# A change to a kernel

A Trainium2 kernel in Tile. Each change is traced through the code before it is run; then its result is given, and at the end why.

## The inputs

From the reference program:

~~~python
kernel_name = 'mk_gnn_ffn_d1_gnn_r8_7d8d88'
~~~

The reference program's inputs, by name, type and shape:

~~~text
x: float32 [1250, 512]
src: int32 [40000]
dst: int32 [40000]
L0_gnn_W1: float32 [512, 16]
L0_gnn_b1: float32 [16]
L0_gnn_W2: float32 [16, 512]
L0_gnn_b2: float32 [512]
L0_ffn_Wr: float32 [512, 8]
L0_ffn_br: float32 [8]
L0_ffn_W1: float32 [8, 512, 256]
L0_ffn_b1: float32 [8, 256]
L0_ffn_W2: float32 [8, 256, 512]
L0_ffn_b2: float32 [8, 512]
~~~

## The kernel

This version passes the check below.

~~~python
from contextlib import ExitStack
import concourse.bass as bass
import concourse.tile as tile
from concourse import mybir
from concourse.masks import make_identity
from concourse._compat import with_exitstack
F32 = mybir.dt.float32
F32R = mybir.dt.float32r
BF16 = mybir.dt.bfloat16
F16 = mybir.dt.float16
I32 = mybir.dt.int32
AF = mybir.ActivationFunctionType
ALU = mybir.AluOpType
AX = mybir.AxisListType
PSUM = bass.MemoryType.PSUM
DRAM = bass.MemoryType.DRAM
P = 125
NT = 10
N = P * NT
NCH = 320
BLOCKS = [(0, 128, 8), (128, 128, 12), (256, 64, 4)]
SPANS = [(0, 64, 6, 8), (64, 128, 8, 6), (128, 192, 10, 4), (192, 256, 12, 4), (256, 320, 4, 8)]
G = 16
ROFF = [0, 8, 20]
NREL = 24
PADL = 6
BW = 636
D = 512
KD = D // 128
F = 16
NE = 8
H = 256
EPS = 1e-5
LNC = [(0, 500), (500, 1000), (1000, 1250)]
C_R, C_W, C_M = F, F + NE, F + NE + F + 1
NA = C_M + 1
NS = 17
NS0 = 14
KZ = 65
KB = 32 + NE
NX = NA - C_R
DX = D + 2
NW = D + NX
@with_exitstack
def gnn_ffn_kernel(
    ctx: ExitStack,
    tc: tile.TileContext,
    x: bass.AP,
    xT: bass.AP,
    src: bass.AP,
    dst: bass.AP,
    g_w1: bass.AP,
    g_b1: bass.AP,
    g_w2: bass.AP,
    g_b2: bass.AP,
    f_wr: bass.AP,
    f_br: bass.AP,
    f_w1: bass.AP,
    f_b1: bass.AP,
    f_w2: bass.AP,
    f_b2: bass.AP,
    out: bass.AP,
):
    nc = tc.nc
    V = nc.vector
    A = nc.scalar
    MM = nc.tensor.matmul
    ctx.enter_context(tc.manual_schedule())
    ctx.enter_context(nc.allow_low_precision(reason="whole numbers, exact in their types"))
    const = ctx.enter_context(tc.tile_pool(name="const", bufs=1))
    dram = ctx.enter_context(tc.tile_pool(name="dram", bufs=1, space=DRAM))
    res = ctx.enter_context(tc.tile_pool(name="res", bufs=1))
    ps = ctx.enter_context(tc.tile_pool(name="ps", bufs=1, space=PSUM))
    rp = ctx.enter_context(tc.tile_pool(name="rp", bufs=1))
    build = ExitStack()
    Cp = build.enter_context(tc.tile_pool(name="Cp", bufs=1, side="right"))
    wk = build.enter_context(tc.tile_pool(name="wk", bufs=1, side="right"))
    edges = ExitStack()
    ed = edges.enter_context(tc.tile_pool(name="ed", bufs=1, side="right"))
    first = ExitStack()
    xp = first.enter_context(tc.tile_pool(name="xp", bufs=1))
    wtile = const.tile([128, 512], BF16, name="wtile")
    V.memset(wtile, 0.0)
    act0 = const.tile([128, 1], F32, name="act0")
    V.memset(act0, 1.0)
    A.activation(act0, act0, AF.Sqrt)
    def keep_warm(dest, n):
        for _ in range(n):
            MM(dest, wtile[:, :128], wtile[:, :dest.shape[1]], start=True, stop=True)
    pwarm = ps.tile([128, 512], F32, name="pwarm", tag="A", bufs=3)
    keep_warm(pwarm, 11)
    idx = {}
    for name, a in (("src", src), ("dst", dst)):
        idx[name] = const.tile([128, 3, P], I32, name=f"idx_{name}")
        nc.sync.dma_start(idx[name][:, 0:2, :],
                          a[64 * P:].rearrange("(b q p) -> q b p", b=2, p=P))
        nc.sync.dma_start(idx[name][:, 2, :], a[:128 * P].rearrange("(q p) -> q p", p=P))
    wa = const.tile([128, KD, NA], F32, name="wa")
    w17 = xp.tile([F + 1, D], F32, name="w17", tag="junk")
    nc.sync.dma_start(w17[:F], g_w2)
    nc.sync.dma_start(w17[F:], g_b2[None, :])
    nc.sync.dma_start(wa[:, :, :F], g_w1.rearrange("(k p) f -> p k f", p=128))
    nc.sync.dma_start(wa[:, :, C_R:C_W], f_wr.rearrange("(k p) e -> p k e", p=128))
    xs = res.tile([P, NT, D], F32, name="xs")
    xTs = xp.tile([128, KD, N], F32, name="xTs")
    for name, T0, T1 in (("T", 0, 1), ("x", 0, 1), ("T", 1, 2), ("x", 1, 2), ("T", 2, 3), ("x", 2, 5)):
        if name == "x":
            for p0, p1 in ((0, 112), (112, P)):
                nc.sync.dma_start(
                    xs[p0:p1, 2 * T0:2 * T1, :].rearrange("p (T j) d -> p T (j d)", j=2),
                    x.rearrange("(T p j) d -> p T (j d)", j=2, p=P)[p0:p1, T0:T1])
        else:
            n0, n1 = LNC[T0]
            nc.sync.dma_start(xTs[:, :, n0:n1], xT[:, :, n0:n1])
    w1 = res.tile([128, NE, KD, H], F32, name="w1")
    for e in range(NE):
        nc.sync.dma_start(w1[:, e], f_w1[e].rearrange("(k p) h -> p k h", p=128))
    ident = const.tile([128, 128], F32, name="ident")
    make_identity(nc, ident)
    identb = const.tile([128, 128], BF16, name="identb")
    A.copy(identb, ident)
    iota16 = ed.tile([128, 128, G], BF16, name="iota16")
    nc.gpsimd.iota(iota16, pattern=[[1, 128], [0, G]], base=0, channel_multiplier=0,
                   allow_small_or_imprecise_dtypes=True)
    ones512 = ed.tile([128, 128], F32, name="ones512")
    nc.gpsimd.memset(ones512, 1.0 / D)
    nc.gpsimd.memset(wa[:, :, C_M:], 1.0 / D)
    lim = const.tile([128, 3], F32, name="lim")
    nc.gpsimd.memset(lim[:64, 1:2], 9.0)
    nc.gpsimd.memset(lim[64:, 1:2], 11.0)
    nc.gpsimd.memset(lim[:64, 0:1], 5.0)
    nc.gpsimd.memset(lim[64:, 0:1], 7.0)
    nc.gpsimd.memset(lim[:64, 2:3], 3.0)
    nc.gpsimd.memset(lim[64:, 2:3], 8192.0)
    one = const.tile([128, 1], F32, name="one")
    nc.gpsimd.memset(one, 1.0)
    eps = const.tile([128, 1], F32, name="eps")
    nc.gpsimd.memset(eps, EPS)
    onesb = const.tile([128, 128], BF16, name="onesb")
    nc.gpsimd.memset(onesb, 1.0)
    iota_x = ed.tile([128, BW], F16, name="iota_x")
    nc.gpsimd.iota(iota_x, pattern=[[1, BW]], base=-PADL, channel_multiplier=0,
                   allow_small_or_imprecise_dtypes=True)
    iota_row = const.tile([128, 128], F32, name="iota_row")
    nc.gpsimd.iota(iota_row, pattern=[[1, 128]], base=0, channel_multiplier=0,
                   allow_small_or_imprecise_dtypes=True)
    iota_p = const.tile([128, 1], F32, name="iota_p")
    nc.gpsimd.iota(iota_p, pattern=[[0, 1]], base=0, channel_multiplier=1,
                   allow_small_or_imprecise_dtypes=True)
    iota_pi = const.tile([128, 1], I32, name="iota_pi")
    nc.gpsimd.iota(iota_pi, pattern=[[0, 1]], base=0, channel_multiplier=1)
    ta = const.tile([P, NT], F32, name="ta")
    nc.gpsimd.iota(ta.rearrange("p (T j) -> p T j", j=2), pattern=[[250, 5], [1, 2]], base=1,
                   channel_multiplier=2, allow_small_or_imprecise_dtypes=True)
    iota_s = const.tile([P, NS, NT], F32, name="iota_s")
    nc.gpsimd.iota(iota_s, pattern=[[1, NS], [0, NT]], base=0, channel_multiplier=0,
                   allow_small_or_imprecise_dtypes=True)
    gb1 = const.tile([P, F], F32, name="gb1")
    br = const.tile([P, NE], F32, name="br")
    wraw = xp.tile([KZ, NW], F32, name="wraw")
    fbr = xp.tile([KB, H + D], F32, name="fbr")
    nc.gpsimd.memset(wraw[:, :D], 0.0)
    nc.gpsimd.memset(fbr, 0.0)
    def late_loads():
        nc.sync.dma_start(gb1, g_b1[None, :].to_broadcast([P, F]))
        nc.sync.dma_start(br, f_br[None, :].to_broadcast([P, NE]))
        for i in range(3):
            nc.sync.dma_start(wraw[16 * i:16 * i + 16, :D], g_w2)
        for i in (48, 64):
            nc.sync.dma_start(wraw[i:i + 1, :D], g_b2[None, :])
        for i in (0, 32):
            nc.sync.dma_start(fbr[i:i + NE, :H], f_b1)
            nc.sync.dma_start(fbr[i:i + NE, H:], f_b2)
    isb = rp.tile([KB, 1], F32, name="isb")
    isi = rp.tile([KB, 1], I32, name="isi")
    reset = rp.tile([P, NE, NT], BF16, name="reset")
    reset_e = rp.tile([P, NT, NE], BF16, name="reset_e")
    tri = rp.tile([P, 128], BF16, name="tri")
    ones9 = rp.tile([128, NE + 1], F32, name="ones9")
    nti = rp.tile([128, NE + 1], I32, name="nti")
    wst = rp.tile([KZ, NW], F32R, name="wst")
    fb = rp.tile([KB, H + D], F32R, name="fb")
    z = rp.tile([P, NT, KZ], F32, name="z")
    def small_constants():
        V.tensor_scalar(isi, iota_pi[:KB], 31, None, op0=ALU.bitwise_and)
        V.tensor_scalar(tri, iota_row[:P], iota_p[:P], -1.0, op0=ALU.is_le, op1=ALU.mult)
        V.tensor_copy(isb, isi)
        V.memset(reset, 1.0)
        V.memset(reset_e, 1.0)
        V.memset(ones9, 1.0)
        V.memset(nti, 0)
        V.memset(reset[:, :, 0:1], 0.0)
        V.memset(reset_e[:, :, 0:1], 0.0)
        V.memset(z[:, :, 48:KZ], 0.0)
        V.memset(z[:, :, 48:KZ:16], 1.0)
        V.memset(a2[:, :, F:], 1.0)
    def weights_router():
        pwT = ps.tile([128, KD, KZ], F32, name="pwT", tag="m", bufs=3)
        for k in range(KD):
            nc.tensor.transpose(pwT[:, k, :], wraw[:, k * 128:(k + 1) * 128], ident[:KZ, :KZ])
        wT = xp.tile([128, KD, KZ], F32, name="wT")
        A.copy(wT, pwT)
        pwr = ps.tile([KZ, NX], F32, name="pwr", tag="m", bufs=3)
        for k in range(KD):
            MM(pwr, wT[:, k, :], wa[:, k, C_R:], start=(k == 0), stop=(k == KD - 1))
        A.copy(wraw[:, D:], pwr)
    def weights_parts():
        for w, raw, r0, r1 in ((wst, wraw, 32, 49), (fb, fbr, 32, KB)):
            A.copy(w, raw)
            V.tensor_sub(w[r0:r1], raw[r0:r1], w[r0:r1].bitcast(F32))
    def split_index(pool, i, name):
        half = pool.tile([128, 3, P], I32, name=f"half_{name}", tag=f"t0{name}")
        V.tensor_scalar(half, i, 1, None, op0=ALU.arith_shift_right)
        q = pool.tile([128, 3, P], I32, name=f"q_{name}", tag=f"t1{name}")
        V.tensor_scalar(q, half, 8389.0, None, op0=ALU.mult)
        par = pool.tile([128, 3, P], I32, name=f"par_{name}")
        V.tensor_scalar(par, i, 1, None, op0=ALU.bitwise_and)
        V.tensor_scalar(q, q, 20, None, op0=ALU.arith_shift_right)
        return half, q, par
    def index_lo(pool, half, q, name):
        lo = pool.tile([128, 3, P], BF16, name=f"lo_{name}")
        V.scalar_tensor_tensor(lo, q, -float(P), half, op0=ALU.mult, op1=ALU.add)
        return lo
    def index_hi(pool, q, par, name):
        hi = pool.tile([128, 3, P], BF16, name=f"hi_{name}")
        V.scalar_tensor_tensor(hi, q, 2.0, par, op0=ALU.mult, op1=ALU.add)
        return hi
    def by_edge(pool, v, name, dt):
        p_ = ps.tile([P, NCH], v.dtype, name=f"pe_{name}", tag="m", bufs=3)
        for b in range(3):
            m0, n, _ = BLOCKS[b]
            nc.tensor.transpose(p_[:, m0:m0 + n], v[:n, b, :],
                                (identb if v.dtype == BF16 else ident)[:n, :n])
        v_ = pool.tile([P, NCH], dt, name=f"e_{name}")
        A.copy(v_, p_)
        return v_
    def bc(v, n=F):
        return v[:, :, None].to_broadcast([P, NT, n])
    phc = res.tile([P, NT, NA], F32, name="phc")
    ss = res.tile([P, NT], F32, name="ss")
    a2 = res.tile([P, NT, F + 1], F32, name="a2")
    x1 = res.tile([P, 2, NT], F32, name="x1")
    r1 = res.tile([P, 2, NT], F32, name="r1")
    sc = res.tile([P, NT], F32, name="sc")
    dinv = r1[:, 0]
    dinv2 = res.tile([P, NT], F32, name="dinv2")
    b1d = res.tile([P, NT, F], F32, name="b1d")
    C = [Cp.tile([128, 10 * W, n], BF16, name=f"C{b}") for b, (m0, n, W) in enumerate(BLOCKS)]
    B = [Cp.tile([n, BW], BF16, name=f"B{b}") for b, (m0, n, W) in enumerate(BLOCKS)]
    cnt = [Cp.tile([n, W // 2, 2], BF16, name=f"cnt{b}") for b, (m0, n, W) in enumerate(BLOCKS)]
    flag = wk.tile([1, 1], I32, name="flag")
    half, q, par = split_index(ed, idx["src"], "f")
    lo = index_lo(ed, half, q, "f")
    e_lo = by_edge(ed, lo, "lo", BF16)
    dmin = ed.tile([128, 3], I32, name="dmin")
    V.tensor_reduce(dmin, idx["dst"], axis=AX.X, op=ALU.min)
    dm2 = ed.tile([128, 3], I32, name="dm2")
    V.tensor_scalar(dm2, dmin, 1, None, op0=ALU.arith_shift_right)
    nd20 = ed.tile([128, 3], F32, name="nd20")
    V.tensor_scalar(nd20, dm2, -20.0, None, op0=ALU.mult)
    hi = index_hi(ed, q, par, "f")
    rel10 = ed.tile([128, 3, P], BF16, name="rel10")
    for b in range(3):
        A.activation(rel10[:, b], idx["dst"][:, b], AF.Identity, scale=10.0, bias=nd20[:, b:b + 1])
    small_constants()
    cb = ed.tile([128, 3, P], BF16, name="cb")
    V.tensor_add(cb, rel10, hi)
    pw = ps.tile([128, KD, F + 1], F32, name="pw", tag="m", bufs=3)
    for k in range(KD):
        nc.tensor.transpose(pw[:, k, :], w17[:, k * 128:(k + 1) * 128], ident[:F + 1, :F + 1])
    e_cb = by_edge(ed, cb, "cb", BF16)
    A.copy(wa[:, :, C_W:C_M], pw)
    pc = ps.tile([128, C_M], F32, name="pc", tag="m", bufs=3)
    for k in range(KD):
        MM(pc, ones512, wa[:, k, :C_M], start=(k == 0), stop=(k == KD - 1))
    olo = [ed.tile([P, 128, G], BF16, name=f"olo{i}") for i in range(2)]
    ocb = [ed.tile([P, 120, G], BF16, name=f"ocb{i}") for i in range(2)]
    for i in range(2):
        nc.gpsimd.memset(olo[i][:, P:, :], 0.0)
    nc.gpsimd.memset(C[0][:, 60:80, 0:64], 0.0)
    nc.gpsimd.memset(C[1][:, 100:120, 0:64], 0.0)
    late_loads()
    groups = []
    for m0, m1, W, nb in SPANS:
        b = [i for i, (a, n, _) in enumerate(BLOCKS) if a <= m0 < a + n][0]
        groups += [(g, W, nb, b) for g in range(m0, m1, G)]
    chains = []
    def step(n):
        for _ in range(n):
            while chains:
                c = chains.pop(0)
                try:
                    next(c)
                except StopIteration:
                    continue
                chains.insert(min(2, len(chains)), c)
                break
    def onehots(i, n):
        g, W, nb, b = groups[i]
        V.tensor_tensor(olo[i % 2][:, :P, :], e_lo[:, None, g:g + G].to_broadcast([P, P, G]),
                        iota16[:P, :P, :], op=ALU.is_equal)
        step(n)
        V.tensor_tensor(ocb[i % 2][:, :10 * W, :],
                        e_cb[:, None, g:g + G].to_broadcast([P, 10 * W, G]),
                        iota16[:P, :10 * W, :], op=ALU.is_equal)
        step(n)
    def counts(i, warm=0):
        g, W, nb, b = groups[i]
        for s in range(0, G, nb):
            n = min(nb, G - s)
            pb = ps.tile([128, n, 10 * W], F32, name=f"pb{g}_{s}", tag="A", bufs=3)
            if s == 0:
                keep_warm(pb.rearrange("p c n -> p (c n)"), warm)
            for c in range(n):
                MM(pb[:, c, :], olo[i % 2][:, :, s + c], ocb[i % 2][:, :10 * W, s + c],
                   start=True, stop=True)
            mo = g + s - BLOCKS[b][0]
            A.copy(C[b][:, :10 * W, mo:mo + n], pb.rearrange("p c n -> p n c"))
    xw = wk.tile([NA, N], F32, name="xw")
    phs = {}
    nx0 = ed.tile([P, NT], F32, name="nx0")
    for t in range(0, NT, 2):
        nc.gpsimd.tensor_scalar(nx0[:, t:t + 2], xs[:, t:t + 2, 0], -1.0, None, op0=ALU.mult)
    def ln_w1(i):
        c, k = divmod(i, KD)
        n0, n1 = LNC[c]
        if k == 0:
            phs[c] = ps.tile([NA, 512], F32, name=f"ph{c}", tag="ph")
        MM(phs[c][:, :n1 - n0], wa[:, k, :], xTs[:, k, n0:n1], start=(k == 0), stop=(k == KD - 1))
        if k == KD - 1:
            A.copy(xw[:, n0:n1], phs[c][:, :n1 - n0])
    def ln_turn():
        pt = ps.tile([P, NT, NA], F32, name="pt", tag="pa")
        for t in range(NT):
            nc.tensor.transpose(pt[:, t, :], xw[:, t * P:t * P + P], ident[:NA, :NA])
        A.copy(phc, pt)
    junk = xp.tile([P, D], F32, name="junk", tag="junk")
    def ln_square(t):
        A.activation(junk, xs[:, t, :], AF.Square, bias=nx0[:, t:t + 1], accum_out=ss[:, t:t + 1])
    dm2f = ed.tile([128, 3], F32, name="dm2f")
    def count_rel(b, pcnt):
        m0, n, W = BLOCKS[b]
        ohr = ed.tile([P, W, n], BF16, name=f"ohr{b}", tag=("t0f", "ohr", "t1f")[b])
        V.tensor_tensor(
            ohr[:, :W, :n].rearrange("p w (g i) -> p w g i", i=G),
            e_rel[:, m0:m0 + n].rearrange("p (g i) -> p g i", i=G)[:, None].to_broadcast(
                [P, W, n // G, G]),
            iota16[:P, 0:10 * W:10, None, :].to_broadcast([P, W, n // G, G]), op=ALU.is_equal)
        for r in range(W):
            c = ROFF[b] + r
            MM(pcnt[:n, c:c + 1], ohr[:, r, :n], onesb[:P, :1], start=True, stop=True)
        A.copy(cnt[b].rearrange("p r j -> p (r j)"), pcnt[:n, ROFF[b]:ROFF[b] + W])
        V.tensor_scalar(B[b], iota_x[:n], dm2f[:n, b:b + 1], None, op0=ALU.is_equal)
    def window_ops(t):
        for b, (m0, n, W) in enumerate(BLOCKS):
            for r in range(W // 2):
                o = PADL + P * t - r
                yield b, r, B[b][:n, o:o + 128]
    def degree(pdeg, t):
        ops = list(window_ops(t))
        for i, (b, r, lhsT) in enumerate(ops):
            MM(pdeg[:, t, :], lhsT, cnt[b][:, r, :], start=(i == 0), stop=(i == len(ops) - 1))
    h3 = [wk.tile([P, NT, 3, F], BF16, name=f"h3_{i}") for i in range(2)]
    hf = wk.tile([P, NT, F], F32, name="hf")
    rest = wk.tile([P, NT, F], F32, name="rest")
    pa = {}
    JOBS = [(0, 0, 4), (0, 4, 8), (1, 0, 4), (1, 4, 8), (1, 8, 12), (2, 0, 4)]
    def first_parts(pdeg):
        V.tensor_scalar(x1[:, 0], pdeg[:P].rearrange("p t j -> p (t j)"), 1.0, None, op0=ALU.add)
        yield V.tensor_add(dm, phc[:, :, C_M], nx0)
        yield V.tensor_mul(dm, dm, dm)
        yield V.scalar_tensor_tensor(ss, dm, -float(D), ss, op0=ALU.mult, op1=ALU.add)
        V.tensor_scalar(x1[:, 1], ss, 1.0 / D, EPS, op0=ALU.mult, op1=ALU.add)
        yield A.activation(r1, x1, AF.Sqrt)
        yield
        yield V.reciprocal(r1, r1)
        yield V.tensor_mul(sc, r1[:, 0], r1[:, 1])
        V.tensor_mul(h3[0][:, :, 0, :], phc[:, :, :F], bc(sc))
        yield V.tensor_mul(hf, phc[:, :, :F], bc(sc))
        yield V.tensor_sub(rest, hf, h3[0][:, :, 0, :])
        yield V.tensor_copy(h3[0][:, :, 1, :], rest)
        yield V.tensor_sub(h3[0][:, :, 2, :], rest, h3[0][:, :, 1, :])
        yield V.tensor_mul(dinv2, dinv, dinv)
        yield V.tensor_mul(b1d, gb1[:, None, :].to_broadcast([P, NT, F]), bc(dinv))
    def window_sums(layer, q):
        b, r0, r1 = JOBS[q]
        n = BLOCKS[b][1]
        py = ps.tile([128, 10, 3, F], F32, name=f"py{layer}_{q}", tag="m", bufs=3)
        for r in range(r0, r1):
            for h in range(NT):
                MM(py[:n, r - r0].rearrange("p c f -> p (c f)"), C[b][:P, r * 10 + h, :],
                   h3[layer][:, h].rearrange("p c f -> p (c f)"), start=(h == 0),
                   stop=(h == NT - 1))
        return py
    def window_parts(layer, q, py):
        b, r0, r1 = JOBS[q]
        n, nr = BLOCKS[b][1], r1 - r0
        y = wk.tile([128, 4, F], F32, name=f"y{layer}_{q}", tag="y", bufs=4)
        y3 = wk.tile([128, 4, 3, F], BF16, name=f"y3{layer}_{q}", tag="y3", bufs=4)
        yield V.tensor_reduce(y[:n, :nr], py[:n, :nr].rearrange("p r c f -> p r f c"), axis=AX.X,
                              op=ALU.add)
        yield V.tensor_copy(y3[:n, :nr, 0, :], y[:n, :nr])
        yield V.tensor_sub(y[:n, :nr], y[:n, :nr], y3[:n, :nr, 0, :])
        yield V.tensor_copy(y3[:n, :nr, 1, :], y[:n, :nr])
        yield V.tensor_sub(y3[:n, :nr, 2, :], y[:n, :nr], y3[:n, :nr, 1, :])
        combine(layer, q, y3)
    def combine(layer, q, y3):
        b, r0, r1 = JOBS[q]
        n = BLOCKS[b][1]
        if q == 0:
            pa[layer] = ps.tile([128, 5, 2, 3, F], F32, name=f"pa{layer}", tag="pa")
        for r in range(r0, r1, 2):
            for t in range(5):
                o = PADL + P * t - r // 2
                MM(pa[layer][:, t].rearrange("p j c f -> p (j c f)"), B[b][:n, o:o + 128],
                   y3[:n, r - r0:r - r0 + 2].rearrange("p j c f -> p (j c f)"),
                   start=(q == 0 and r == r0 and t == 0), stop=False, skip_group_check=True)
    def loops(layer):
        MM(pa[layer].rearrange("p t j c f -> p (t j c f)"), identb[:P],
           h3[layer].rearrange("p t c f -> p (t c f)"), start=False, stop=True,
           skip_group_check=True)
        V.tensor_reduce(hf, pa[layer][:P].rearrange("p t j c f -> p (t j) f c"), axis=AX.X,
                        op=ALU.add)
    dd = dram.tile([N, DX], F32, name="dd")
    dm = ed.tile([P, NT], F32, name="dm")
    wid = ed.tile([128, 3], F32, name="wid")
    dmax = ed.tile([128, 3], F32, name="dmax")
    for i in range(len(groups)):
        onehots(i, 1 if i < 14 else 3)
        if i == 0:
            V.tensor_sub(wa[:, :, :C_M], wa[:, :, :C_M],
                         pc[:, None, :].to_broadcast([128, KD, C_M]))
        counts(i)
        if 1 <= i <= 6:
            ln_w1(2 * i - 2)
            ln_w1(2 * i - 1)
        for t in {1: (0,), 2: (1, 2), 3: (3, 4)}.get(i, (i + 1,) if 3 < i <= 8 else ()):
            ln_square(t)
        if i == 1:
            V.tensor_copy(dm2f, dm2)
            V.tensor_reduce(dmax, idx["dst"], axis=AX.X, op=ALU.max)
        if i == 2:
            e_rel = by_edge(ed, rel10, "rel", BF16)
            V.scalar_tensor_tensor(wid, dm2, -2.0, dmax, op0=ALU.mult, op1=ALU.add)
            pcnt = ps.tile([128, NREL], F32, name="pcnt", tag="m", bufs=3)
        if i in (3, 4, 5):
            count_rel(i - 3, pcnt)
        if i == 3:
            V.tensor_tensor(wid, wid, lim, op=ALU.is_gt)
            pv = ps.tile([1, 3], F32, name="pv", tag="m", bufs=3)
            MM(pv, one, wid, start=True, stop=True)
        if i == 5:
            V.tensor_reduce(flag, pv, axis=AX.X, op=ALU.max)
        if i == 7:
            ln_turn()
        if i == 6:
            pdeg = ps.tile([128, 5, 2], F32, name="pdeg", tag="m", bufs=3)
            for t in range(5):
                degree(pdeg, t)
        if i == 8:
            chains.append(first_parts(pdeg))
        if i == 9:
            weights_router()
        if i == 10:
            weights_parts()
        if i == 12:
            first.close()
            wp = ctx.enter_context(tc.tile_pool(name="wp", bufs=1, reuse_waits="tile"))
            w2 = wp.tile([128, NE, 2, D], F32R, name="w2")
            for e in range(NE):
                nc.sync.dma_start(w2[:, e].bitcast(F32),
                                  f_w2[e].rearrange("(m p) o -> p m o", p=128))
            nc.sync.dma_start(dd[:, :D], x)
        if 14 <= i:
            chains.append(window_parts(0, i - 14, window_sums(0, i - 14)))
    step(99)
    loops(0)
    pwarm = ps.tile([128, 512], F32, name="pwarm1", tag="A", bufs=3)
    keep_warm(pwarm, 13)
    edges.close()
    hp = ctx.enter_context(tc.tile_pool(name="hp", bufs=1, reuse_waits="tile"))
    w2h = hp.tile([128, NE, 2, D], F32R, name="w2h")
    for e in range(0, NE, 2):
        A.activation(w2h[:, e:e + 2], w2[:, e:e + 2].bitcast(F32), AF.Copy, scale=-1.0)
        nc.gpsimd.dma_start(w2[:, e:e + 2].bitcast(F32), w2h[:, e:e + 2].bitcast(F32),
                            accum_op=ALU.add)
    V.tensor_mul(hf, hf, bc(dinv2))
    V.tensor_add(hf, hf, b1d)
    V.tensor_scalar(h3[1][:, :, 0, :], hf, 0.0, None, op0=ALU.max)
    V.scalar_tensor_tensor(rest, hf, 0.0, h3[1][:, :, 0, :], op0=ALU.max, op1=ALU.subtract)
    V.tensor_copy(h3[1][:, :, 1, :], rest)
    V.tensor_sub(h3[1][:, :, 2, :], rest, h3[1][:, :, 1, :])
    for q in range(6):
        chains.append(window_parts(1, q, window_sums(1, q)))
        step(4)
    step(99)
    loops(1)
    V.tensor_mul(a2[:, :, :F], hf, bc(dinv))
    pwarm = ps.tile([128, 512], F32, name="pwarm2", tag="A", bufs=3)
    keep_warm(pwarm, 4)
    def general_path():
        with ExitStack() as gs:
            ga = gs.enter_context(tc.tile_pool(name="ga", bufs=1))
            gw = gs.enter_context(tc.tile_pool(name="gw", bufs=2))
            eg = {}
            for name in ("src", "dst"):
                half, q, par = split_index(ga, idx[name], f"g{name}")
                lo = index_lo(ga, half, q, f"g{name}")
                hi = index_hi(ga, q, par, f"g{name}")
                eg[name] = (by_edge(ga, lo, f"glo{name}", F32),
                            by_edge(ga, hi, f"ghi{name}", F32))
            def onehots(name, m, dt):
                lo, hi = eg[name]
                o = gw.tile([P, P], dt, name=f"o{name}{m}", tag=f"o{name}{dt}")
                V.tensor_scalar(o, iota_row[:P, :P], lo[:, m:m + 1], None, op0=ALU.is_equal)
                oh = gw.tile([P, NT], dt, name=f"oh{name}{m}", tag=f"oh{name}{dt}")
                V.tensor_scalar(oh, iota_row[:P, :NT], hi[:, m:m + 1], None, op0=ALU.is_equal)
                return o, oh
            pdeg = ps.tile([P, NT], F32, name="gpdeg", tag="ph")
            for m in range(NCH):
                o, oh = onehots("dst", m, BF16)
                MM(pdeg, o, oh, start=(m == 0), stop=(m == NCH - 1))
            gd = ga.tile([P, NT], F32, name="gd")
            V.tensor_scalar(gd, pdeg, 1.0, None, op0=ALU.add)
            A.activation(gd, gd, AF.Sqrt)
            V.reciprocal(gd, gd)
            V.tensor_mul(sc, gd, r1[:, 1])
            hs = ga.tile([P, NT, F], F32, name="ghs")
            V.tensor_mul(hs, phc[:, :, :F], bc(sc))
            h3 = ga.tile([P, NT, 3, F], BF16, name="gh3")
            rest = ga.tile([P, NT, F], F32, name="grest")
            for layer in range(2):
                V.tensor_copy(h3[:, :, 0, :], hs)
                V.tensor_sub(rest, hs, h3[:, :, 0, :])
                V.tensor_copy(h3[:, :, 1, :], rest)
                V.tensor_sub(h3[:, :, 2, :], rest, h3[:, :, 1, :])
                acc = ps.tile([P, NT, F], F32, name=f"gacc{layer}", tag="pa")
                for m in range(NCH):
                    o, oh = onehots("src", m, BF16)
                    pT = ps.tile([P, P], BF16, name=f"pT{layer}_{m}", tag="m", bufs=3)
                    nc.tensor.transpose(pT, o, identb[:P, :P])
                    oT = gw.tile([P, P], BF16, name=f"oT{layer}_{m}", tag="oT")
                    A.copy(oT, pT)
                    pg = ps.tile([P, NT, 3 * F], F32, name=f"pg{layer}_{m}", tag="A", bufs=3)
                    MM(pg.rearrange("p t f -> p (t f)"), oT, h3.rearrange("p t c f -> p (t c f)"),
                       start=True, stop=True)
                    pick = gw.tile([P, NT, 3 * F], F32, name=f"pick{layer}_{m}", tag="pick", bufs=1)
                    V.tensor_mul(pick, pg, bc(oh, 3 * F))
                    msg = gw.tile([P, F], F32, name=f"msg{layer}_{m}", tag="msg")
                    V.tensor_reduce(msg, pick.rearrange("p t (c f) -> p f c t", c=3), axis=AX.XY,
                                    op=ALU.add)
                    od, odh = onehots("dst", m, F32)
                    put = gw.tile([P, NT, F], F32, name=f"put{layer}_{m}", tag="put")
                    V.tensor_mul(put, bc(odh), msg[:, None, :].to_broadcast([P, NT, F]))
                    MM(acc.rearrange("p t f -> p (t f)"), od, put.rearrange("p t f -> p (t f)"),
                       start=(m == 0), stop=(m == NCH - 1))
                V.tensor_add(hs, acc, hs)
                V.tensor_mul(hs, hs, bc(gd))
                if layer == 0:
                    V.tensor_add(hs, hs, gb1[:, None, :].to_broadcast([P, NT, F]))
                    V.scalar_tensor_tensor(hs, hs, 0.0, bc(gd), op0=ALU.max, op1=ALU.mult)
            V.tensor_copy(a2[:, :, :F], hs)
    general = nc.values_load(flag[0:1, 0:1], min_val=0, max_val=128)
    build.close()
    with tc.If(general > 0):
        general_path()
    rt = ctx.enter_context(tc.tile_pool(name="rt", bufs=1, reuse_waits="tile"))
    MASK = -4096
    fp = ctx.enter_context(tc.tile_pool(name="fp", bufs=2, reuse_waits="tile"))
    iota_r = rt.tile([P, 128, NT], BF16, name="iota_r")
    nc.gpsimd.iota(iota_r, pattern=[[1, 128], [0, NT]], base=0, channel_multiplier=0,
                   allow_small_or_imprecise_dtypes=True)
    pwarm = ps.tile([128, 512], F32, name="pwarm3", tag="A", bufs=3)
    keep_warm(pwarm, 5)
    V.tensor_scalar(
        z[:, :, :64].rearrange("p t (i f) -> p t i f", f=32)[:, :, :, :F].bitcast(I32),
        a2[:, :, None, :F].to_broadcast([P, NT, 2, F]).bitcast(I32), MASK, None,
        op0=ALU.bitwise_and)
    V.tensor_sub(z[:, :, F:32], a2[:, :, :F], z[:, :, :F])
    zT = rt.tile([KZ, NT, P], F32R, name="zT")
    pax = ps.tile([P, NT, NX], F32, name="pax", tag="pa")
    for t0 in range(0, NT, 4):
        n = min(4, NT - t0)
        pz = ps.tile([KZ, 4, P], F32, name=f"pzT{t0}", tag="m", bufs=3)
        for i in range(n):
            nc.tensor.transpose(pz[:, i, :], z[:, t0 + i, :], ident[:P, :P])
        (V.tensor_copy if t0 == 4 else A.copy)(zT[:, t0:t0 + n, :], pz[:, :n, :])
    def add_d(t, engine):
        po = ps.tile([P, D], F32, name=f"pz{t}", tag="A", bufs=3)
        MM(po, zT[:, t, :], wst[:, :D], start=True, stop=True)
        (A.copy if engine is A else V.tensor_copy)(xs[:, t, :], po)
        if t % 2:
            nc.gpsimd.dma_start(
                dd[125 * (t - 1):125 * (t + 1), :D].rearrange("(p j) d -> p j d", j=2),
                xs[:, t - 1:t + 1, :], accum_op=ALU.add)
    add_d(0, V)
    add_d(1, A)
    for t in range(NT):
        MM(pax[:, t, :], zT[:, t, :], wst[:, D:], start=True, stop=True)
    add_d(2, V)
    add_d(3, A)
    st = rt.tile([P, NT, 2], F32, name="st")
    qf = rt.tile([P, NT, F + 2], F32, name="qf")
    V.tensor_copy(qf[:, :, F + 1], ss)
    V.scalar_tensor_tensor(qf[:, :, :F + 1], phc[:, :, C_W:C_M], 2.0, pax[:, :, NE:NE + F + 1],
                           op0=ALU.mult, op1=ALU.add)
    lg = rt.tile([P, NT, NE], F32, name="lg")
    V.tensor_add(lg, pax[:, :, :NE], phc[:, :, C_R:C_W])
    V.tensor_mul(qf[:, :, :F + 1], qf[:, :, :F + 1], a2)
    V.tensor_add(st[:, :, 0], pax[:, :, NX - 1], phc[:, :, C_M])
    sd = rt.tile([P, NT], F32, name="sd")
    V.tensor_reduce(sd, qf, axis=AX.X, op=ALU.add)
    A.activation(sd, sd, AF.Sqrt, scale=1.0 / D, bias=eps[:P])
    add_d(4, A)
    V.reciprocal(st[:, :, 1], sd)
    for j in range(2):
        nc.sync.dma_start(dd[:, D:].rearrange("(T p j) d -> j p T d", p=P, j=2)[j],
                          st.rearrange("p (T j) d -> j p T d", j=2)[j])
    for t in range(5, NT):
        add_d(t, A)
    bs = rt.tile([P, NT, NE], F32, name="bs")
    V.tensor_mul(bs, br[:, None, :].to_broadcast([P, NT, NE]), bc(sd, NE))
    V.tensor_add(lg, lg, bs)
    best = rt.tile([P, NT], F32, name="best")
    V.tensor_reduce(best, lg, axis=AX.X, op=ALU.max)
    key = rt.tile([P, NT, NE], F32, name="key")
    V.tensor_tensor(key, lg, bc(best, NE), op=ALU.is_equal)
    seen = rt.tile([P, NT, NE], F32, name="seen")
    V.tensor_tensor_scan(seen.rearrange("p t e -> p (t e)"),
                         reset_e.rearrange("p t e -> p (t e)"),
                         key.rearrange("p t e -> p (t e)"), 0.0, op0=ALU.mult, op1=ALU.add)
    mask = rt.tile([P, NE, NT], BF16, name="mask")
    V.scalar_tensor_tensor(mask.rearrange("p e t -> p t e"), seen, 1.0, key, op0=ALU.is_equal,
                           op1=ALU.mult)
    run = rt.tile([P, NE, NT], BF16, name="run")
    V.tensor_tensor_scan(run.rearrange("p e t -> p (e t)"), reset.rearrange("p e t -> p (e t)"),
                         mask.rearrange("p e t -> p (e t)"), 0.0, op0=ALU.mult, op1=ALU.add)
    pn = ps.tile([128, NE], F32, name="pn", tag="m", bufs=3)
    MM(pn, onesb[:P], run[:, :, NT - 1], start=True, stop=True)
    prk = ps.tile([128, NE, NT], F32, name="prk", tag="m", bufs=3)
    MM(prk.rearrange("p e t -> p (e t)"), onesb[:P], run.rearrange("p e t -> p (e t)"),
       start=True, stop=False)
    MM(prk.rearrange("p e t -> p (e t)"), tri, mask.rearrange("p e t -> p (e t)"),
       start=False, stop=True)
    V.tensor_scalar(nti[:, 1:], pn, 63.5, 1.0 / 128, op0=ALU.add, op1=ALU.mult)
    base = rt.tile([128, NE + 1], F32, name="base")
    V.tensor_tensor_scan(base, ones9, nti, 0.0, op0=ALU.mult, op1=ALU.add)
    slot = rt.tile([P, NE, NT], F32, name="slot")
    V.scalar_tensor_tensor(slot, base[:P, :NE, None].to_broadcast([P, NE, NT]), 128.0, prk[:P],
                           op0=ALU.mult, op1=ALU.add)
    ge = rt.tile([128, NS, NE], F32, name="ge")
    V.tensor_tensor(ge, iota_row[:, :NS, None].to_broadcast([128, NS, NE]),
                    base[:, None, 1:].to_broadcast([128, NS, NE]), op=ALU.is_ge)
    V.tensor_mul(slot, slot, mask)
    ej = rt.tile([128, NS], F32, name="ej")
    V.tensor_reduce(ej, ge, axis=AX.X, op=ALU.add)
    sl = rt.tile([P, NT], F32, name="sl")
    V.tensor_reduce(sl, slot.rearrange("p e t -> p t e"), axis=AX.X, op=ALU.add)
    sli = rt.tile([P, NT], I32, name="sli")
    V.tensor_scalar(sli, sl, -63.5, 1.0 / 128, op0=ALU.add, op1=ALU.mult)
    slb = rt.tile([P, NT], BF16, name="slb")
    V.scalar_tensor_tensor(slb, sli, -128.0, sl, op0=ALU.mult, op1=ALU.add)
    oht = rt.tile([P, NS, NT], F32, name="oht")
    V.tensor_tensor(oht, sli[:, None, :].to_broadcast([P, NS, NT]), iota_s, op=ALU.is_equal)
    ohr = rt.tile([P, 128, NT], F16, name="ohr")
    V.tensor_tensor(ohr, slb[:, None, :].to_broadcast([P, 128, NT]), iota_r, op=ALU.is_equal)
    tv = rt.tile([P, NS, NT], F16, name="tv")
    V.tensor_mul(tv, oht, ta[:, None, :].to_broadcast([P, NS, NT]))
    ptk = ps.tile([128, NS], F32, name="ptk", tag="m", bufs=3)
    for t in range(NT):
        MM(ptk, ohr[:, :, t], tv[:, :, t], start=(t == 0), stop=(t == NT - 1))
    pwarm = ps.tile([128, 512], F32, name="pwarm4", tag="A", bufs=3)
    keep_warm(pwarm, 16)
    gix = rt.tile([128, NS], I32, name="gix")
    V.tensor_scalar(gix, ptk, -1.0, 0.0, op0=ALU.add, op1=ALU.max)
    V.tensor_scalar(ej, ej, float(NE - 1), None, op0=ALU.min)
    eji = rt.tile([1, NS + 3], I32, name="eji")
    V.tensor_copy(eji[:, :NS], ej[0:1])
    V.tensor_copy(eji[:, NS:NS + 1], base[0:1, NE:])
    bsel = rt.tile([KB, NS, 128], F32R, name="bsel")
    bs0 = rt.tile([KB, NS], F32, name="bs0")
    V.tensor_scalar(bs0, ej[:KB], isb, None, op0=ALU.is_equal)
    A.copy(bsel, bs0[:, :, None].to_broadcast([KB, NS, 128]))
    emp = rt.tile([128, NS], F32, name="emp")
    V.tensor_scalar(emp, ptk, 0.0, 8192.0, op0=ALU.is_equal, op1=ALU.mult)
    six = rt.tile([128, NS], I32, name="six")
    V.scalar_tensor_tensor(six, ptk, -1.0, emp, op0=ALU.add, op1=ALU.add)
    scatters = []
    S = {}
    def gather(j):
        S["xg", j] = fp.tile([128, DX], F32, name=f"xg{j}", tag="xg", bufs=6)
        nc.gpsimd.indirect_dma_start(
            out=S["xg", j], out_offset=None, in_=dd,
            in_offset=bass.IndirectOffsetOnAxis(ap=gix[:, j:j + 1], axis=0))
    def norm(j):
        xg = S["xg", j]
        S["xn", j] = fp.tile([128, D], F32, name=f"xn{j}", tag="xn", bufs=3)
        V.tensor_scalar(S["xn", j], xg[:, :D], xg[:, D:D + 1], xg[:, D + 1:], op0=ALU.subtract,
                        op1=ALU.mult)
    def turn_x(j):
        pt = ps.tile([128, KD, 128], F32, name=f"pt{j}", tag="A", bufs=3)
        for k in range(KD):
            nc.tensor.transpose(pt[:, k, :], S["xn", j][:, k * 128:(k + 1) * 128], ident)
        S["xnT", j] = fp.tile([128, KD, 128], F32, name=f"xnT{j}", tag="xnT")
        A.copy(S["xnT", j], pt)
    def layer1(j):
        S["e", j] = e = nc.tensor.value_load(eji[0:1, j:j + 1], min_val=0, max_val=NE - 1)
        p1 = ps.tile([128, H], F32, name=f"p1{j}", tag="m", bufs=3)
        MM(p1, bsel[:, j, :], fb[:, :H], start=True, stop=False)
        for k in range(KD):
            MM(p1, S["xnT", j][:, k, :], w1[:, bass.ds(e, 1), k, :], start=False,
               stop=(k == KD - 1))
        S["h", j] = fp.tile([128, H], F32, name=f"h{j}", tag="h")
        A.activation(S["h", j], p1, AF.Relu)
    def turn_h(j):
        p_ = ps.tile([128, 2, 128], F32, name=f"ph{j}", tag="m", bufs=3)
        for m in range(2):
            nc.tensor.transpose(p_[:, m, :], S["h", j][:, m * 128:(m + 1) * 128], ident)
        S["hT", j] = hT = fp.tile([128, 3, 2, 128], F32R, name=f"hT{j}", tag="hT")
        A.copy(hT[:, 0], p_)
        A.activation(hT[:, 1], p_, AF.Copy, scale=-1.0)
        V.tensor_sub(hT[:, 2], hT[:, 0].bitcast(F32), p_)
    def layer2(j):
        p2 = ps.tile([128, D], F32, name=f"p2{j}", tag="A", bufs=3)
        MM(p2, bsel[:, j, :], fb[:, H:], start=True, stop=False)
        hT = S["hT", j]
        for m in range(2):
            for i, w in ((0, w2), (1, w2h), (2, w2h)):
                MM(p2, hT[:, i, m, :], w[:, bass.ds(S["e", j], 1), m, :], start=False,
                   stop=(m == 1 and i == 2))
        ot = fp.tile([128, D], F32, name=f"ot{j}", tag="ot", bufs=3)
        V.tensor_add(ot, S["xg", j][:, :D], p2)
        s_ = nc.gpsimd.indirect_dma_start(
            out=out, out_offset=bass.IndirectOffsetOnAxis(ap=six[:, j:j + 1], axis=0),
            in_=ot, in_offset=None, bounds_check=N - 1, oob_is_err=False)
        for o in scatters:
            tc.declare_no_dep(s_.ins, o.ins, reason="rows of other tokens")
        scatters.append(s_)
    def ffn(j0, j1):
        def on(f, j):
            if j0 <= j < j1:
                f(j)
        for j in range(j0 - 4, j1):
            on(gather, j + 4)
            on(norm, j + 3)
            on(turn_x, j + 2)
            on(turn_h, j)
            on(layer1, j + 1)
            on(layer2, j)
    ffn(0, NS0)
    more = nc.values_load(eji[0:1, NS:NS + 1], min_val=0, max_val=NS)
    with tc.If(more > NS0):
        ffn(NS0, NS)
_INS = [
    "x", "xT", "src", "dst", "L0_gnn_W1", "L0_gnn_b1", "L0_gnn_W2", "L0_gnn_b2", "L0_ffn_Wr",
    "L0_ffn_br", "L0_ffn_W1", "L0_ffn_b1", "L0_ffn_W2", "L0_ffn_b2",
]
def kernel(**inputs):
    import numpy as np
    import concourse.bacc as bacc
    from concourse.bass_utils import run_bass_kernel_spmd
    nc = bacc.Bacc("TRN2", target_bir_lowering=False, num_devices=1)
    x = np.asarray(inputs["x"]).reshape(5, P, 2, KD, 128)
    inputs = dict(inputs, xT=x.transpose(4, 3, 0, 2, 1).reshape(128, KD, NT * P))
    arrays, args = {}, []
    for name in _INS:
        a = np.ascontiguousarray(inputs[name])
        arrays[f"in_{name}"] = a
        args.append(nc.dram_tensor(f"in_{name}", a.shape, mybir.dt.from_np(a.dtype),
                                   kind="ExternalInput").ap())
    out = nc.dram_tensor("out", (N, D), F32, kind="ExternalOutput").ap()
    with tile.TileContext(nc) as tc:
        gnn_ffn_kernel(tc, *args, out)
    r = run_bass_kernel_spmd(nc, [arrays], core_ids=[0])
    return r.results[0]["out"]
~~~

## The check

Each version is built for the chip and then run in the instruction-level simulator with its race detector on. The run must end, and the outputs must be finite and agree with the reference within bounds. A version can fail by a data race, a semaphore race, a deadlock, NaN or inf, wrong values, a read of memory that it has not written, or a refusal by the build. The simulator fills memory that was never written with NaN and refuses most reads of bytes that still belong to an earlier tile. Tile gives a tile its slot at its first write; tiles of one tag take their slots in the order in which the code first writes them, while other ready work may be reordered; a deadlock over slots is found when the kernel is built.

## Change 1, to the kernel above

~~~diff
--- before.py
+++ after.py
@@ -157,8 +157,8 @@
                    allow_small_or_imprecise_dtypes=True)
     gb1 = const.tile([P, F], F32, name="gb1")
     br = const.tile([P, NE], F32, name="br")
-    wraw = xp.tile([KZ, NW], F32, name="wraw")
-    fbr = xp.tile([KB, H + D], F32, name="fbr")
+    wraw = rp.tile([KZ, NW], F32, name="wraw")
+    fbr = rp.tile([KB, H + D], F32, name="fbr")
     nc.gpsimd.memset(wraw[:, :D], 0.0)
     nc.gpsimd.memset(fbr, 0.0)
     def late_loads():
@@ -204,10 +204,12 @@
         for k in range(KD):
             MM(pwr, wT[:, k, :], wa[:, k, C_R:], start=(k == 0), stop=(k == KD - 1))
         A.copy(wraw[:, D:], pwr)
-    def weights_parts():
-        for w, raw, r0, r1 in ((wst, wraw, 32, 49), (fb, fbr, 32, KB)):
-            A.copy(w, raw)
-            V.tensor_sub(w[r0:r1], raw[r0:r1], w[r0:r1].bitcast(F32))
+    def weights_high():
+        A.copy(wst, wraw)
+        A.copy(fb, fbr)
+    def weights_low():
+        for w, raw, r1 in ((wst, wraw, 49), (fb, fbr, KB)):
+            V.tensor_sub(w[32:r1], raw[32:r1], w[32:r1].bitcast(F32))
     def split_index(pool, i, name):
         half = pool.tile([128, 3, P], I32, name=f"half_{name}", tag=f"t0{name}")
         V.tensor_scalar(half, i, 1, None, op0=ALU.arith_shift_right)
@@ -268,6 +270,7 @@
     pw = ps.tile([128, KD, F + 1], F32, name="pw", tag="m", bufs=3)
     for k in range(KD):
         nc.tensor.transpose(pw[:, k, :], w17[:, k * 128:(k + 1) * 128], ident[:F + 1, :F + 1])
+    keep_warm(pwarm, 10)
     e_cb = by_edge(ed, cb, "cb", BF16)
     A.copy(wa[:, :, C_W:C_M], pw)
     pc = ps.tile([128, C_M], F32, name="pc", tag="m", bufs=3)
@@ -425,12 +428,16 @@
     dm = ed.tile([P, NT], F32, name="dm")
     wid = ed.tile([128, 3], F32, name="wid")
     dmax = ed.tile([128, 3], F32, name="dmax")
+    e_rel = by_edge(ed, rel10, "rel", BF16)
+    sums = {}
     for i in range(len(groups)):
-        onehots(i, 1 if i < 14 else 3)
+        onehots(i, 1 if i < 15 else 3)
         if i == 0:
             V.tensor_sub(wa[:, :, :C_M], wa[:, :, :C_M],
                          pc[:, None, :].to_broadcast([128, KD, C_M]))
-        counts(i)
+        if i == 7:
+            ln_turn()
+        counts(i, 1 if 7 <= i else 0)
         if 1 <= i <= 6:
             ln_w1(2 * i - 2)
             ln_w1(2 * i - 1)
@@ -440,7 +447,6 @@
             V.tensor_copy(dm2f, dm2)
             V.tensor_reduce(dmax, idx["dst"], axis=AX.X, op=ALU.max)
         if i == 2:
-            e_rel = by_edge(ed, rel10, "rel", BF16)
             V.scalar_tensor_tensor(wid, dm2, -2.0, dmax, op0=ALU.mult, op1=ALU.add)
             pcnt = ps.tile([128, NREL], F32, name="pcnt", tag="m", bufs=3)
         if i in (3, 4, 5):
@@ -451,8 +457,6 @@
             MM(pv, one, wid, start=True, stop=True)
         if i == 5:
             V.tensor_reduce(flag, pv, axis=AX.X, op=ALU.max)
-        if i == 7:
-            ln_turn()
         if i == 6:
             pdeg = ps.tile([128, 5, 2], F32, name="pdeg", tag="m", bufs=3)
             for t in range(5):
@@ -462,7 +466,7 @@
         if i == 9:
             weights_router()
         if i == 10:
-            weights_parts()
+            weights_high()
         if i == 12:
             first.close()
             wp = ctx.enter_context(tc.tile_pool(name="wp", bufs=1, reuse_waits="tile"))
@@ -471,8 +475,15 @@
                 nc.sync.dma_start(w2[:, e].bitcast(F32),
                                   f_w2[e].rearrange("(m p) o -> p m o", p=128))
             nc.sync.dma_start(dd[:, :D], x)
-        if 14 <= i:
-            chains.append(window_parts(0, i - 14, window_sums(0, i - 14)))
+        for q, py in sums.items():
+            chains.append(window_parts(0, q, py))
+        sums.clear()
+        q = {13: 0, 14: 1, 15: 2, 16: 3, 17: 4, 19: 5}.get(i)
+        if q is not None:
+            sums[q] = window_sums(0, q)
+    step(99)
+    chains.append(window_parts(0, 5, sums[5]))
+    step(99)
     step(99)
     loops(0)
     pwarm = ps.tile([128, 512], F32, name="pwarm1", tag="A", bufs=3)
@@ -490,6 +501,7 @@
     V.scalar_tensor_tensor(rest, hf, 0.0, h3[1][:, :, 0, :], op0=ALU.max, op1=ALU.subtract)
     V.tensor_copy(h3[1][:, :, 1, :], rest)
     V.tensor_sub(h3[1][:, :, 2, :], rest, h3[1][:, :, 1, :])
+    weights_low()
     for q in range(6):
         chains.append(window_parts(1, q, window_sums(1, q)))
         step(4)
~~~

### Trace

**Step 1. The hunks.**
- a. `wraw` [65, 538] and `fbr` [40, 768], both F32, move from pool `xp` (closed at i == 12) to `rp` (open to the end).
- b. `weights_parts` splits into `weights_high` (ScalarE copies into `wst`, `fb`) and `weights_low` (VectorE subtraction on rows 32:49 and 32:40).
- c. Ten more matmuls into `pwarm`, PSUM tag "A".
- d. `e_rel` moves before the loop (tag "m"); chain steps stay at 1 through i = 14; `ln_turn` moves before `counts(7)`; one warm matmul into `pb` from i = 7.
- e, f. The old `e_rel` and `ln_turn` calls go.
- g. i == 10 calls `weights_high`.
- h. `window_sums(0, q)` runs at i = 13, 14, 15, 16, 17, 19; its chain joins one trip later, job 5's after the loop.
- i. `weights_low()` runs before layer 1.

**Step 2. Does SBUF still hold everything at i == 12 (hunk a)?** `first.close()` frees `xp`, then `wp` takes `w2`, 8·2·512·4 = 32768 bytes per partition. Open beside it are const, res, rp, Cp, wk and ed. Bytes per partition, each tile rounded up to 32:
- const: wtile 1024, idx 3008, wa 672, ident 512, identb 256, onesb 256, iota_row 512, iota_s 704, ta 64, gb1 64, seven tiles of 32 (act0, lim, one, eps, iota_p, iota_pi, br) 224. Sum 7296.
- res: xs 20480, w1 32768, phc 1696, a2 704, b1d 640, x1 and r1 192, ss, sc, dinv2 192. Sum 56672.
- rp before the change: wst 2176, fb 3072, z 2624, tri 256, reset and reset_e 320, ones9 and nti 128, isb and isi 64. Sum 8640. After it: plus wraw 2176 and fbr 3072, 13888.
- Cp: C 20480 + 30720 + 5120, B 3·1280, cnt 96. Sum 60256.
- wk: xw 5024, h3 1920, hf and rest 1280, y 4·256, y3 4·384, flag 32. Sum 10816.
- ed: iota16 4096, ones512 512, iota_x 1280, tag t0f 2048 (ohr0 is 8·128·2), tag t1f 1504, par 1504, lo, hi, rel10, cb 3072, e_lo, e_cb, e_rel 1920, olo 8192, ocb 7680, tag ohr 3072, nx0 and dm 128, six tiles of 32 192. Sum 35200.

Passing version: 7296 + 56672 + 8640 + 60256 + 10816 + 35200 + 32768 = 211648. Changed version: 216896.

The Trainium skill, "SBUF — State Buffer", gives 224 KiB active per partition, less 16 KiB of descriptor scratch, about 208 KiB = 212992 bytes. The passing total lies 1344 below that; the changed total lies 3904 above. Fewer partitions do not save bytes: a tile of 65 or 40 rows still reserves its width on all 128.

**Step 3. Cross-check of the limit.** Without the reuse of tags `t0f` and `t1f` for `ohr0` and `ohr2`, the passing total would grow by 1504 + 512 to 213664, over 212992. That reuse fits a kernel packed against this limit. Before i == 12 the sum is unchanged, since the 5248 bytes only change pools: 207232. After `edges.close()`, `hp` takes `w2h`: 216896 − 35200 + 32768 = 214464, against 209216 before. That point is over by 1472 as well. The allocator's lines are not printed; the sums rest on each open pool reserving all its tags.

**Step 4. Is `h3[0]` complete when `window_sums(0, 0)` reads it (hunk h)?** `first_parts` joins at the end of i == 8. `onehots(i, 1)` calls `step(1)` twice, and no other chain exists, so i = 9 to 13 give 10 advances. The yields in order: 1 `tensor_add(dm`, 2 `tensor_mul(dm`, 3 `ss`, 4 Sqrt, 5 bare, 6 `reciprocal`, 7 `sc`, 8 `h3[0][:, :, 0, :]` with `hf`, 9 `rest`, 10 `tensor_copy(h3[0][:, :, 1, :], rest)`, 11 `tensor_sub(h3[0][:, :, 2, :], ...)`. At the end of i = 13 the matmuls read `h3[layer][:, h].rearrange("p c f -> p (c f)")`, all three parts. Advance 11 is traced only in `onehots(14, 1)`, after those reads. In the passing version the first read followed 10 + 6 advances. So job 0 reads part 2 of `h3[0]` before any write. This is a certain fault of the run. Job 1 at i = 14 follows advance 12 and reads a full tile.

**Step 5. Are the `C` blocks complete?** There are 20 groups: i = 0–7 fill `C[0]`, 8–15 fill `C[1]`, 16–19 fill `C[2]`. Job 2 (b = 1) is traced after `counts(15)`, jobs 3 and 4 at 16 and 17, job 5 (b = 2) after `counts(19)`. Every read follows its last `A.copy(C[b]...)`.

**Step 6. Tag "m", three slots.** Before the loop: pe_lo, pw, pe_cb, pc, pe_rel. `pe_rel` needs a slot that the copy into `e_cb` or `A.copy(wa[:, :, C_W:C_M], pw)` frees, both traced earlier; `rel10` is written earlier still. In the loop: pcnt, pv, pdeg, pwT, pwr, then py0 (13), py1 (14), py2 (15), py3 (16), py4 (17), py5 (19). The chain of job 0 joins at the end of 14 and its `tensor_reduce` of py0 runs in `onehots(15, 3)`, ahead of py3. py1 is reduced in 16, before py4 at 17; py2 in 17, before py5 at 19. No cycle forms. `sums[5]` is set after `sums.clear()` at i = 19 and exists for the last append. Job 0 leads, so its `combine` with `start=True` opens `pa[0]`.

**Step 7. Warm matmuls (hunks c, d).** `pwarm` is the only "A" tile live at hunk c and nothing reads it. For `pb` the widths are 6·80 = 480, 4·100 = 400, 4·120 = 480, 8·40 = 320, within the 512 columns of `wtile` and of a bank. Each later `MM(pb[:, c, :], ..., start=True, stop=True)` overwrites its own columns, so the zeros leave no trace.

**Step 8. `ln_turn` and the weights.** `ln_w1(11)` at i = 6 writes the last span of `xw`, before `ln_turn` at i = 7. `weights_high` follows `weights_router` (i == 9), which fills `wraw[:, D:]`. `weights_low` reads `wraw` and `fbr`, alive in `rp`, with both inputs starting at partition 32; it precedes the first readers, `add_d` for `wst` and `layer1` for `fb`. Values are the same as before.

**Step 9. Weighing.** Two faults stand. The early read of `h3[0][:, :, 2, :]` is certain, but only once the simulator runs. The SBUF excess, 216896 and 214464 against about 212992, is met when the kernel is built, so it ranks first. Should the usable space prove larger than that figure, the unwritten read at i = 13 would fail the run instead. The forecast is a refusal by the build for lack of SBUF space at `w2`.

Verdict before the run: the build refuses it (chance of passing: 2 in 100).

### Result

The version was refused by the build.

~~~text
ValueError: Not enough space for pool "wp" with 32 kb per partition, max_allocated=0 in MemoryType.SB. There was 28.03125 kb per partition left
  Pool allocated at kernel.py:472
  line 785, in kernel: gnn_ffn_kernel(tc, *args, out)
~~~

## Trying a fix

Step 2 found this: `wp` needs 32 kb, 28.03125 kb remain, so 4064 bytes lack; its sum said 3904. `wraw` and `fbr` cost 5248. With both back in `xp`, `weights_low` moves before `first.close()`. Step 4's unwritten `h3[0]` part also needs its eleventh advance.

~~~diff
--- before.py
+++ after.py
@@ -158,6 +158,6 @@
     gb1 = const.tile([P, F], F32, name="gb1")
     br = const.tile([P, NE], F32, name="br")
-    wraw = rp.tile([KZ, NW], F32, name="wraw")
-    fbr = rp.tile([KB, H + D], F32, name="fbr")
+    wraw = xp.tile([KZ, NW], F32, name="wraw")
+    fbr = xp.tile([KB, H + D], F32, name="fbr")
     nc.gpsimd.memset(wraw[:, :D], 0.0)
     nc.gpsimd.memset(fbr, 0.0)
@@ -432,5 +432,5 @@
     sums = {}
     for i in range(len(groups)):
-        onehots(i, 1 if i < 15 else 3)
+        onehots(i, 1 if i < 13 else 3)
         if i == 0:
             V.tensor_sub(wa[:, :, :C_M], wa[:, :, :C_M],
@@ -469,4 +469,5 @@
             weights_high()
         if i == 12:
+            weights_low()
             first.close()
             wp = ctx.enter_context(tc.tile_pool(name="wp", bufs=1, reuse_waits="tile"))
@@ -502,5 +503,4 @@
     V.tensor_copy(h3[1][:, :, 1, :], rest)
     V.tensor_sub(h3[1][:, :, 2, :], rest, h3[1][:, :, 1, :])
-    weights_low()
     for q in range(6):
         chains.append(window_parts(1, q, window_sums(1, q)))
~~~

Moving 5248 bytes back leaves 28704 + 5248 = 33952 bytes for `wp`, 1184 more than `w2` needs, and `hp` regains its old room. Both subtractions follow their copies and precede the release of `xp`. Trips 9 to 12 give 8 advances and trip 13 gives 6, so all of `h3[0]` is written before `window_sums(0, 0)`. PSUM slots still turn over without a cycle. The remaining risk is a hidden fault in the moved work. Chance of passing: 90 in 100.

The patched version passed the check.

The run confirms that the patched version fits SBUF and computes right values in the check; it was not run on a chip. The patch cures the build's fault. It gives up the late `weights_low()` and the single steps at i = 13 and 14. The added advances were not tested alone, so they are not proven necessary by a run; joining `first_parts` at `i == 7` would be another place for them.

## Why change 1 failed

The rule comes from the message: a pool must fit in the space that the open pools leave. In the original kernel `wraw` and `fbr` lie in `xp`, which `first.close()` frees just before `wp` opens.

The second fault has its own rule, from the check: a version can fail by a read of memory that it has not written. In the original kernel the first `window_sums` came at i = 14, behind the three-step advances of that trip. No run showed this fault.

On a chip. The build refuses this version, so no program exists and nothing reaches a chip.

The trace in hindsight. Step 2 decided it, and its ground holds: the pools beside `wp` recount to 184128 bytes, and to 216896 with `w2`.

Steps 2 and 3 rested on allocator lines that are not printed and on the skill's approximate 212992. The message settles that doubt: 184128 + 28704 = 212832, so 160 bytes lie between the skill's approximate 212992 and the allocator's figure. The original kernel's margin is 1184 where step 2 had 1344.

The second excess at `w2h` in step 3 (214464) and the early read in step 4 (10 advances against 11) recount correctly. Neither was reached in a run: the build stopped at `wp`, and the patched version removes both.

To carry over. When a change moves tiles from a pool that closes early into one that stays open, add up the bytes per partition at each later pool allocation, here `wp` right after `first.close()`. A tile with few rows still costs its full width.
